# A change to a kernel

A Trainium2 kernel in raw Bass. Each change is traced through the code before it is run; then its result is given, and at the end why.

## The inputs

The reference program's inputs, by name, type and shape:

~~~text
L0_attn_u: float32 [8, 512, 128]
L0_attn_W_in: float32 [1064, 128]
L0_attn_conv_w: float32 [288, 1, 4]
L0_attn_conv_b: float32 [288]
L0_attn_dt_bias: float32 [8]
L0_attn_A_log: float32 [8]
L0_attn_D_param: float32 [8]
L0_attn_ln_gamma: float32 [256]
L0_attn_ln_beta: float32 [256]
L0_attn_W_gate: float32 [256, 256]
L0_attn_b_gate: float32 [256]
L0_attn_W_out: float32 [128, 512]
L0_ffn_shared_up: float32 [2, 64, 128]
L0_ffn_shared_down: float32 [2, 128, 64]
L0_ffn_routed_up: float32 [16, 64, 128]
L0_ffn_routed_down: float32 [16, 128, 64]
L0_ffn_router_w: float32 [16, 128]
L1_attn_Wq: float32 [128, 128]
L1_attn_bq: float32 [128]
L1_attn_Wk: float32 [128, 128]
L1_attn_bk: float32 [128]
L1_attn_Wv: float32 [128, 128]
L1_attn_bv: float32 [128]
L1_attn_Wo: float32 [128, 128]
L1_attn_bo: float32 [128]
L1_attn_g1: float32 [128]
L1_attn_b1: float32 [128]
L1_attn_W1: float32 [128, 512]
L1_attn_c1: float32 [512]
L1_attn_W2: float32 [512, 128]
L1_attn_c2: float32 [128]
L1_attn_g2: float32 [128]
L1_attn_b2: float32 [128]
L1_ffn_gate_w: float32 [8, 128]
L1_ffn_gate_b: float32 [8]
L1_ffn_w1: float32 [8, 512, 128]
L1_ffn_b1: float32 [8, 512]
L1_ffn_w2: float32 [8, 128, 512]
L1_ffn_b2: float32 [8, 128]
~~~

## The kernel

This version passes the check below. Parts that the changes do not touch are left out, as marked.

~~~python
from contextlib import ExitStack
import numpy as np
import concourse.bass as bass
from concourse import mybir
F32 = mybir.dt.float32
BF16 = mybir.dt.bfloat16
ALU = mybir.AluOpType
ACT = mybir.ActivationFunctionType
AXX = mybir.AxisListType.X
P = 128
BATCH, SEQ = 8, 512
TILES = SEQ // P
NT = BATCH * TILES
EPS = 1e-5
HEADS, HDIM, NSTATE, INNER, TAPS = 8, 32, 16, 256, 4
# ... lines 16 to 19 left out
GROUPS = 4
KEYS = 3 * WIN
FFN = 512
EXP1, EDIM1 = 8, 512
# ... lines 24 to 31 left out
    at, out = 0, {}
    for name, width in layout:
# ... lines 34 to 36 left out
def wait(eng, sem, value):
    if isinstance(value, int) and value <= 0:
        return
    eng.wait_ge(sem, value)
# ... lines 41 to 44 left out
def over_sequences(eng, body):
    body(0)
    with eng.Fori(1, BATCH) as n:
        body(n)
class Core:
    def __init__(self, nc, ctx):
        self.nc, self.ctx = nc, ctx
    def sb(self, name, shape, dt=F32):
        t = self.ctx.enter_context(self.nc.sbuf_tensor(name, shape, dt))
        return t
    def sem(self, name):
        return self.ctx.enter_context(self.nc.semaphore(name))
def norm_phase(nc, core, tag, x, x_loaded, w_small, n_small, n_exp, bias_row, logits, top8, xn_tokens):
    with ExitStack() as ctx:
        sb = lambda name, shape, dt=F32: ctx.enter_context(nc.sbuf_tensor(tag + name, shape, dt))
        sem = lambda name: ctx.enter_context(nc.semaphore(tag + name))
# ... lines 61 to 123 left out
            def _(pool):
                def sequence(n):
                    pool.wait_ge(mv_done, TILES * n + TILES)
                    wait(pool, xn_done, TILES * n)
                    nc.gpsimd.tensor_tensor(var_eps[:, :], mean_var[:, :, 1], core.eps[:, 0:TILES], ALU.add).then_inc(vareps_done, 1)
                    pool.wait_ge(vareps_done, n + 1)
                    nc.gpsimd.tensor_tensor(rstd[:, :], var_eps[:, :], core.minus_half[:, 0:TILES], ALU.pow).then_inc(rstd_done, 1)
                pool.wait_ge(core.params_in, core.params_count)
                over_sequences(pool, sequence)
# ... lines 133 to 154 left out
            def _(act):
                def sequence(n):
                    for c in range(TILES):
                        t = n * TILES + c
                        act.wait_ge(turned, t + 1)
                        wait(act, small_mm, t - TILES + 1)
                        nc.scalar.activation(xnT_tile[:, c, :], ps_turn[c % 2][:, 0:P], ACT.Copy).then_inc(xnT_done, 1)
                        nc.scalar.activation(core.xnT[:, bass.ds(t * P, P)], ps_turn[c % 2][:, 0:P], ACT.Copy).then_inc(xnT_done, 1)
                        if xn_tokens is not None:
                            nc.scalar.activation(xn_tokens[:, bass.ds(t * P, P)], xn[:, c, :], ACT.Copy).then_inc(xnT_done, 1)
                over_sequences(act, sequence)
def routing0_phase(nc, core, logits, top8, dt_bias, a_log):
    with ExitStack() as ctx:
        sb = lambda name, shape, dt=F32: ctx.enter_context(nc.sbuf_tensor("r0_" + name, shape, dt))
        sem = lambda name: ctx.enter_context(nc.semaphore("r0_" + name))
# ... lines 170 to 237 left out
            def _(act):
                act.wait_ge(dve_step, 1)
                nc.scalar.activation(one_plus[:, :, :], pre[:, :, :], ACT.Abs).then_inc(abs_done, 1)
                act.wait_ge(abs_done, 1)
                nc.scalar.activation(small_exp[:, :, :], one_plus[:, :, :], ACT.Exp, scale=-1.0).then_inc(act_ready, 1)
                nc.scalar.activation(a_exp[:, :], a_log, ACT.Exp).then_inc(act_ready, 1)
                act.wait_ge(dve_step, 2)
                nc.scalar.activation(shifted[:, :, :], shifted[:, :, :], ACT.Exp).then_inc(act_ready, 1)
                act.wait_ge(dve_step, 10)
                nc.scalar.activation(log_1p[:, :, :], one_plus[:, :, :], ACT.Ln).then_inc(act_ready, 1)
                act.wait_ge(sums_copied, 2)
                nc.scalar.activation(core.exp_cum[:, :, :], core.cum[:, :, :], ACT.Exp).then_inc(act_ready, 1)
                nc.scalar.activation(flat(core.exp_total), core.bank[1][:, 0:NT * HEADS], ACT.Exp).then_inc(act_ready, 1)
                nc.scalar.activation(core.w_end[:, :, :], core.w_end[:, :, :], ACT.Exp).then_inc(act_ready, 1)
            @block.tensor
            def _(pe):
                pe.wait_ge(decay_ready, 1)
                nc.tensor.matmul(core.bank[0][:, 0:NT * HEADS], core.upper[:, :], flat(decay), start=True, stop=True).then_inc(sums_ready, 1)
                nc.tensor.matmul(core.bank[1][:, 0:NT * HEADS], core.ones[:, :], flat(decay), start=True, stop=True).then_inc(sums_ready, 1)
def experts0_phase(nc, core, w_up, w_down):
    with ExitStack() as ctx:
        sb = lambda name, shape, dt=F32: ctx.enter_context(nc.sbuf_tensor("m0_" + name, shape, dt))
        sem = lambda name: ctx.enter_context(nc.semaphore("m0_" + name))
# ... lines 261 to 263 left out
        up_done, gelu_done, gates_in, spread_done, gated_done, down_done, added = (
# ... lines 265 to 270 left out
        with nc.Block() as block:
# ... lines 272 to 308 left out
            def _(act):
                def sequence(n):
                    for m in range(UPS):
                        act.wait_ge(up_done, n * UPS + m + 1)
                        if m == 0:
                            wait(act, down_done, (n - 1) * UPS + 1)
                            out = gated[:, 0, :]
                        else:
                            wait(act, gated_done, n * ROUTED + m - 2)
                            out = hidden[:, (m - 1) % 2, :]
                        nc.scalar.activation(out, ps_up[m % 3][:, :], ACT.Gelu).then_inc(gelu_done, 1)
                over_sequences(act, sequence)
            @block.gpsimd
            def _(pool):
                def sequence(n):
                    for m in range(1, UPS):
                        wait(pool, spread_done, n * ROUTED + m - 2)
                        nc.gpsimd.tensor_copy(
                            gates[:, (m - 1) % 2, :, :].rearrange("p c (e u) -> p c e u", e=2),
                            core.gates0[:, bass.ds(n * TILES, TILES), 2 * (m - 1):2 * m].unsqueeze(3).to_broadcast(
                                [P, TILES, 2, EDIM0])).then_inc(gates_in, 1)
                over_sequences(pool, sequence)
            @block.vector
            def _(dve):
                def add(n):
                    dve.wait_ge(down_done, (n + 1) * UPS)
                    here = core.x[:, bass.ds(n * SEQ, SEQ)]
# ... lines 336 to 347 left out
def skip_phase(nc, core, w_zx, w_out):
    with ExitStack() as ctx:
        sb = lambda name, shape, dt=F32: ctx.enter_context(nc.sbuf_tensor("sk_" + name, shape, dt))
        sem = lambda name: ctx.enter_context(nc.semaphore("sk_" + name))
        silu = sb("silu", [P, 2, SEQ])
        skip = sb("skip", [P, 2, SEQ])
        in_done, silu_done, skip_done, out_done, added = (
# ... lines 355 to 357 left out
        with nc.Block() as block:
# ... lines 359 to 382 left out
            def _(act):
                def sequence(n):
                    for k in range(2):
                        act.wait_ge(in_done, 4 * n + 2 * k + 1)
                        wait(act, skip_done, 2 * (n - 1) + k + 1)
                        nc.scalar.activation(silu[:, k, :], ps_in[2 * k][:, :], ACT.Silu).then_inc(silu_done, 1)
                over_sequences(act, sequence)
            @block.vector
            def _(dve):
                def add(n):
                    dve.wait_ge(out_done, n + 1)
                    here = core.x[:, bass.ds(n * SEQ, SEQ)]
                    nc.vector.tensor_tensor(here, ps_out[:, :], here, ALU.add).then_inc(added, 1)
                def sequence(n):
                    wait(dve, out_done, n)
# ... lines 398 to 405 left out
def conv_phase(nc, core, w_xbc, conv_w, conv_b):
    with ExitStack() as ctx:
        sb = lambda name, shape, dt=F32: ctx.enter_context(nc.sbuf_tensor("cv_" + name, shape, dt))
        sem = lambda name: ctx.enter_context(nc.semaphore("cv_" + name))
# ... lines 410 to 415 left out
        pads_zero, in_done, first_tap, taps_done, silu_done, turned, kept = (
            sem("pads_zero"), sem("in_done"), sem("first_tap"), sem("taps_done"), sem("silu_done"), sem("turned"), sem("kept"))
        ps_in = core.bank[0:3]
        ps_turn = core.bank[3:5]
        with nc.Block() as block:
            @block.tensor
            def _(pe):
                def project(n):
                    for m in range(3):
                        wait(pe, first_tap, 3 * (n - 1) + m + 1)
                        nc.tensor.matmul(ps_in[m][:, :], w_xbc[:, m * P:(m + 1) * P],
                                         core.xnT[:, bass.ds(n * SEQ, SEQ)], start=True, stop=True).then_inc(in_done, 1)
# ... lines 428 to 488 left out
def ssm_phase(nc, core, w_gate, w_out, gamma, beta, b_gate, d_param):
    with ExitStack() as ctx:
        sb = lambda name, shape, dt=F32: ctx.enter_context(nc.sbuf_tensor("ss_" + name, shape, dt))
        sem = lambda name: ctx.enter_context(nc.semaphore("ss_" + name))
# ... lines 493 to 516 left out
        s = type("Sems", (), {k: sem(k) for k in names.split()})
# ... lines 518 to 521 left out
        HALF = HEADS // 2
# ... lines 523 to 525 left out
        with nc.Block() as block:
            @block.gpsimd
            def _(pool):
                def prepare(n, c):
# ... lines 530 to 538 left out
                    wait(pool, s.y_done, t - 1)
# ... lines 540 to 557 left out
                def steps(n):
                    for c in range(TILES):
                        if live(n, c, 0):
                            prepare(n, c)
                        if live(n, c, 2):
                            root(*back(n, c, 2))
# ... lines 564 to 566 left out
            def _(pe):
# ... lines 568 to 603 left out
                def gate(n):
                    pe.wait_ge(s.yT_done, 2 * TILES * (n + 1))
                    pe.wait_ge(s.added, n + 1)
# ... lines 607 to 611 left out
                def out(n):
# ... lines 613 to 618 left out
                    last.then_inc(s.out_done, 1)
                def steps(n):
                    for c in range(TILES):
                        if live(n, c, 0):
                            chunk(n, c)
                        ready = c == TILES - 1 and live(n, 0, 1)
                        if ready:
                            gate(n - 1)
                        if live(n, c, 1):
                            outputs(*back(n, c, 1))
                        if ready:
                            out(n - 1)
                        if live(n, c, 3):
                            turn(*back(n, c, 3))
                pe.sem_inc(s.out_done, 1)
# ... lines 634 to 637 left out
            def _(act):
                def exponentials(n, c):
                    t = tile(n, c)
                    for half in range(2):
                        act.wait_ge(s.diff_done, 2 * t + half + 1)
                        here = mix[:, half * HALF:(half + 1) * HALF, :]
                        nc.scalar.activation(here, here, ACT.Exp).then_inc(s.exp_done, 1)
# ... lines 645 to 652 left out
                def squash(n):
                    act.wait_ge(s.out_done, n + 1)
# ... lines 655 to 658 left out
                def steps(n):
                    for c in range(TILES):
                        if live(n, c, 0):
                            exponentials(n, c)
                        if c == TILES - 1 and live(n, 0, 1):
                            squash(n - 1)
                        if live(n, c, 3):
                            keep(*back(n, c, 3))
# ... lines 667 to 670 left out
            def _(dve):
                dve.sem_inc(s.added, 1)
                nc.vector.tensor_scalar(half_bias[:, :], b_gate, 0.5, None, ALU.mult).then_inc(s.halves_ready, 1)
                nc.vector.tensor_scalar(half_out[:, :], w_out[:, 2 * P:4 * P], 0.5, None, ALU.mult).then_inc(s.halves_ready, 1)
                def differences(n, c):
                    t = tile(n, c)
                    for half in range(2):
                        wait(dve, s.weights_done, 2 * (t - 1) + half + 1)
                        dve.wait_ge(s.spread_done, 2 * t + half + 1)
                        here = core.cum[:, bass.ds(t, 1), half * HALF:(half + 1) * HALF].rearrange("p o h -> p (o h)")
                        nc.vector.tensor_tensor(mix[:, half * HALF:(half + 1) * HALF, :],
                                                ps_spread[half][:, :].rearrange("p (h t) -> p h t", h=HALF),
                                                here.unsqueeze(2).to_broadcast([P, HALF, P]), ALU.subtract).then_inc(s.diff_done, 1)
# ... lines 684 to 686 left out
                def update_state(n, c):
# ... lines 688 to 694 left out
                    nc.vector.tensor_tensor(new.rearrange("p (h d) -> p h d", h=HEADS), old.rearrange("p (h d) -> p h d", h=HEADS),
                                            fade.unsqueeze(2).to_broadcast([NSTATE, HEADS, HDIM]), ALU.mult).then_inc(s.scaled_done, 1)
                    dve.wait_ge(s.scaled_done, 2 * n + c)
                    nc.vector.tensor_tensor(new, ps_state[0:NSTATE, 0:INNER], new, ALU.add).then_inc(s.state_done, 1)
                def finish(n, c):
                    t = tile(n, c)
                    b = c % 2
                    here = y[:, b, :]
# ... lines 703 to 705 left out
                    if c:
                        fade = core.exp_cum[:, bass.ds(t, 1), :].rearrange("p o h -> p (o h)")
                        nc.vector.tensor_tensor(here.rearrange("p (h d) -> p h d", h=HEADS),
                                                ps_y[:, INNER:2 * INNER].rearrange("p (h d) -> p h d", h=HEADS),
                                                fade.unsqueeze(2).to_broadcast([P, HEADS, HDIM]), ALU.mult).then_inc(s.inter_done, 1)
                        dve.wait_ge(s.inter_done, 6 * n + 2 * c - 1)
                        nc.vector.tensor_tensor(here, here, x_d[:, b, :], ALU.add).then_inc(s.inter_done, 1)
                        dve.wait_ge(s.inter_done, 6 * n + 2 * c)
                        nc.vector.tensor_tensor(here, ps_y[:, 0:INNER], here, ALU.add).then_inc(s.y_free, 1)
                    else:
                        nc.vector.tensor_tensor(here, ps_y[:, 0:INNER], x_d[:, b, :], ALU.add).then_inc(s.y_free, 1)
                    dve.wait_ge(s.y_free, t + 1)
                    nc.vector.bn_stats(stats[:, b, :], here).then_inc(s.y_done, 1)
                    dve.wait_ge(s.y_done, t + 1)
# ... lines 720 to 743 left out
                def add(n):
                    dve.wait_ge(s.out_done, n + 2)
                    here = core.x[:, bass.ds(n * SEQ, SEQ)]
                    nc.vector.tensor_tensor(here, ps_out[:, :], here, ALU.add).then_inc(s.added, 1)
# ... lines 748 to 767 left out
def attention_phase(nc, core, wq, wk, wv, bq, bk, bv, head_mask, same_head, one_hot, key_mask):
    with ExitStack() as ctx:
        sb = lambda name, shape, dt=F32: ctx.enter_context(nc.sbuf_tensor("at_" + name, shape, dt))
        sem = lambda name: ctx.enter_context(nc.semaphore("at_" + name))
        STEPS = TILES * GROUPS
        BT = P // WIN
        RING = 4
# ... lines 775 to 788 left out
        s = type("Sems", (), {k: sem(k) for k in names.split()})
# ... lines 790 to 810 left out
        with nc.Block() as block:
            @block.gpsimd
            def _(pool):
                half = q_spread[:, 2:4, :, :, :]
                nc.gpsimd.memset(half.rearrange("p g b h q -> p (g b h q)"), 0.0).then_inc(s.cleared, 1)
                def repeat_tokens(n, j):
                    t = TILES * n + j
                    wait(pool, s.v_mm, t - TILES + 1 if isinstance(n, int) else TILES * (n - 1) + j + 1)
                    wait(pool, s.q_done, GROUPS * (t - 1))
                    nc.gpsimd.tensor_copy(x_rep[:, j * BT:(j + 1) * BT, :, :],
                                          core.xnT[:, bass.ds(t * P, P)].rearrange("p (b q) -> p b q", q=WIN)
                                          .unsqueeze(2).to_broadcast([P, BT, GROUPS, WIN])).then_inc(s.x_ready, 1)
                def spread_queries(n, j):
                    pool.wait_ge(s.q_rows_done, TILES * n + j + 1)
                    wait(pool, s.score_mm, STEPS * n + GROUPS * (j - 3))
                    pool.wait_ge(s.x_ready, min(TILES * n + j + 2, NT) if isinstance(n, int) else TILES * n + j + 2)
                    for g in range(GROUPS):
                        rows = slice(WIN * g, WIN * g + WIN)
                        all_heads = [WIN, BT, GROUPS, WIN]
                        wait(pool, s.q_done, GROUPS * (TILES * n + j) + g)
                        nc.gpsimd.tensor_tensor(
# ... lines 832 to 837 stand in the diff
                            repeat_tokens(n, j)
# ... lines 839 to 846 stand in the diff
                sp.dma_start(kT[:, :, :].rearrange("p g k -> p (g k)"), key_mask).then_inc(s.keys_in, 16)
            @block.tensor
            def _(pe):
                def keys_queries(n, j):
                    t = TILES * n + j
# ... lines 852 to 862 left out
                def scores(n, u):
# ... lines 864 to 866 left out
                    if g == 0:
                        pe.wait_ge(s.q_done, GROUPS * (TILES * n + j + 1))
# ... lines 869 to 896 left out
                def steps(n):
                    for u in range(STEPS):
                        if tile := tile_due(n, u, 0):
                            keys_queries(*tile)
                        if tile := tile_due(n, u, VALUES):
                            values(*tile)
                        if step := step_due(n, u, SCORES):
                            scores(*step)
                        if step := step_due(n, u, WEIGH):
                            weigh_values(*step)
# ... lines 907 to 910 left out
            def _(act):
                def keys_queries(n, j):
                    t = TILES * n + j
                    act.wait_ge(s.kq_mm, t + 1)
                    wait(act, s.score_mm, STEPS * n + GROUPS * (j - 2))
# ... lines 916 to 919 left out
                    wait(act, s.q_done, GROUPS * (t - 1))
                    nc.scalar.activation(q_rows[:, j % 2, :], ps_kq[:, P:2 * P], ACT.Identity, bias=bq).then_inc(s.q_rows_done, 1)
                def exponential(n, u):
                    act.wait_ge(s.diff_done, n * STEPS + u + 1)
                    here = probs[:, u % RING, :]
                    nc.scalar.activation(here, here, ACT.Exp).then_inc(s.exp_done, 1)
                def pack(n, j):
                    t = TILES * n + j
                    act.wait_ge(s.pv_mm, GROUPS * (t + 1))
# ... lines 929 to 936 left out
                def final(n, j):
                    t = TILES * n + j
                    act.wait_ge(s.attended_done, t + 2)
                    nc.scalar.activation(core.xnT[:, bass.ds(t * P, P)], attended[:, j % 2, :], ACT.Identity, bias=bv).then_inc(s.final_done, 1)
                def steps(n):
                    for u in range(STEPS):
                        if tile := tile_due(n, u, 0):
                            keys_queries(*tile)
                        if step := step_due(n, u, SCORES):
                            exponential(*step)
                        if tile := tile_due(n, u, PACK):
                            pack(*tile)
                        if tile := tile_due(n, u, FINAL):
                            final(*tile)
                act.sem_inc(s.final_done, 1)
                act.wait_ge(s.keys_in, 16)
                act.wait_ge(s.cleared, 2)
# ... lines 954 to 958 left out
            def _(dve):
                dve.wait_ge(core.params1_in, core.params1_count)
                nc.vector.memset(q_spread[:, 0:2, :, :, :].rearrange("p g b h q -> p (g b h q)"), 0.0).then_inc(s.cleared, 1)
                dve.wait_ge(s.cleared, 2)
# ... lines 963 to 966 left out
                nc.vector.tensor_copy(v_ones[:, :, WIN:], heads.to_broadcast([P, BLOCKS * GROUPS, WIN])).then_inc(s.set_up, 1)
                def values(n, j):
                    t = TILES * n + j
                    dve.wait_ge(s.v_mm, t + 1)
                    wait(dve, s.pv_mm, STEPS * n + GROUPS * (j - 2))
                    nc.vector.tensor_tensor(v_ones[:, j * STEPS:(j + 1) * STEPS, 0:WIN], ps_v[:, :].rearrange("k (a d) -> k a d", d=WIN),
                                            heads.to_broadcast([P, STEPS, WIN]), ALU.mult).then_inc(s.v_done, 1)
# ... lines 974 to 1000 left out
                def steps(n):
                    for u in range(STEPS):
                        if tile := tile_due(n, u, VALUES_OUT):
                            values(*tile)
                        if step := step_due(n, u, SCORES):
                            maximum(*step)
                        if step := step_due(n, u, TURN):
                            turn(*step)
                        if step := step_due(n, u, SCORES):
                            differences(*step)
                        if tile := tile_due(n, u, DIVIDE):
                            divide(*tile)
                over_sequences(dve, steps)
                steps(BATCH)
def mlp_phase(nc, core, wo, w_f1, w_f2, c1, bo, g1, b1, c2, g2, b2):
    with ExitStack() as ctx:
        sb = lambda name, shape, dt=F32: ctx.enter_context(nc.sbuf_tensor("ml_" + name, shape, dt))
        sem = lambda name: ctx.enter_context(nc.semaphore("ml_" + name))
# ... lines 1019 to 1032 left out
        s = type("Sems", (), {k: sem(k) for k in names.split()})
        raw_done, stats_done, mv_done, vareps_done, rstd_done, norm_done = (
            [sem(f"{k}{i}") for i in range(2)] for k in ("raw_done", "stats_done", "mv_done", "vareps_done", "rstd_done", "norm_done"))
# ... lines 1036 to 1039 left out
        here = lambda t, n: t[:, bass.ds(n * SEQ, SEQ)].rearrange("p (c d) -> p c d", c=TILES)
        with nc.Block() as block:
            @block.gpsimd
            def _(pool):
                def inputs(n):
                    wait(pool, s.wo_mm, n)
                    nc.gpsimd.tensor_copy(aT[:, :], core.xnT[:, bass.ds(n * SEQ, SEQ)]).then_inc(s.a_ready, 1)
                    wait(pool, raw_done[0], n)
                    nc.gpsimd.tensor_copy(base[:, :, :], here(core.xn2, n)).then_inc(s.base_part, 1)
# ... lines 1049 to 1072 left out
                def steps(n):
                    if live(n, 0, 0):
                        inputs(n)
                        root(n, 0)
                        scale_h(n)
                    if live(n, 0, 1):
                        root(n - 1, 1)
                        finish(n - 1)
# ... lines 1081 to 1109 left out
                def steps(n):
                    if live(n, 0, 0):
                        project(n)
                    if live(n, 0, 1):
                        mlp(n - 1)
# ... lines 1115 to 1117 left out
            def _(act):
                def steps(n):
                    act.wait_ge(s.turned, n + 1)
                    nc.scalar.activation(hT[:, :], ps_turn[:, :], ACT.Copy).then_inc(s.hT_done, 1)
                    wait(act, s.f2_mm, n)
                    for m in range(HID):
                        act.wait_ge(s.f1_mm, HID * n + m + 1)
                        nc.scalar.activation(hidden[:, m, :], ps_f1[m % 2][:, :], ACT.Gelu_apprx_tanh,
                                             bias=c1[:, m:m + 1]).then_inc(s.gelu_done, 1)
                over_sequences(act, steps)
            @block.vector
            def _(dve):
# ... lines 1130 to 1150 left out
                def second(n):
# ... lines 1152 to 1158 left out
                    nc.vector.tensor_tensor(here(core.x, n), here(core.x, n), raw[1][:, :, :], ALU.add).then_inc(s.added, 1)
                    dve.wait_ge(s.added, n + 1)
                def steps(n):
                    if live(n, 0, 0):
                        first(n)
                    if live(n, 0, 1):
# ... lines 1165 to 1171 stand in the diff
        at_w1, n_w1 = columns(W1)
        at_c1, n_c1 = columns(C1)
        at_r1, n_r1 = columns(R1)
        w1 = lsb("w1", [P, n_w1])
        c1 = lsb("c1", [P, n_c1 + GROUPS + 2 * WIN])
        r1 = lsb("r1", [P, n_r1])
        core.xn2 = lsb("xn2", [P, NT * P])
        logits = lsb("logits1", [P, NT, EXP1])
        top8 = lsb("top1", [P, NT, 8])
        core.params1_in, core.params1_count = lsem("params1_in"), 48
        W = lambda name: w1[:, at_w1[name][0]:at_w1[name][1]]
        C = lambda name: c1[:, at_c1[name][0]:at_c1[name][1]]
        R = lambda name: r1[:, at_r1[name][0]:at_r1[name][1]]
        with nc.Block() as block:
            @block.sync
            def _(sp):
                sp.dma_start(w1[:, :], ins["w1"]).then_inc(core.params1_in, 16)
# ... lines 1189 to 1200 stand in the diff
    key_mask = np.zeros((GROUPS, WIN, GROUPS, BLOCKS + 2, WIN), np.float32)
    for g in range(GROUPS):
        for which, r in enumerate([r for r in range(GROUPS) if r != g]):
            for blk in range(which, BLOCKS, 3):
                key_mask[r, :, g, blk] = np.where((key >= query) & (blk > 0), 0.0, -1e30)
                key_mask[r, :, g, blk + 2] = np.where((key <= query) & (blk < BLOCKS - 1), 0.0, -1e30)
    head_mask = ((channel[:, None] // AHD) % GROUPS == np.arange(GROUPS)) / np.sqrt(AHD)
# ... lines 1208 to 1221 left out
SLOTS = NT + EXP1 - 1
HID1 = EDIM1 // P
RING = 3
def places_phase(nc, core, logits, top8):
    with ExitStack() as ctx:
        sb = lambda name, shape, dt=F32: ctx.enter_context(nc.sbuf_tensor("pl_" + name, shape, dt))
        sem = lambda name: ctx.enter_context(nc.semaphore("pl_" + name))
# ... lines 1229 to 1232 left out
        before = sb("before", [P, EXP1, NT])
        over = sb("over", [P, EXP1, NT])
        tiles_of = sb("tiles_of", [P, EXP1])
        tiles_to = sb("tiles_to", [P, EXP1])
        start = sb("start", [P, EXP1])
        passed = sb("passed", [P, SLOTS, EXP1])
        slot_e = sb("slot_e", [P, SLOTS])
        place = sb("place", [P, NT])
        dve_step, chosen_done, counted = sem("dve_step"), sem("chosen_done"), sem("counted")
        flat = lambda t: t[:, :, :].rearrange("p a b -> p (a b)")
# ... lines 1243 to 1248 stand in the diff
            @block.vector
            def _(dve):
                count = [0]
                def step(ins):
                    count[0] += 1
# ... lines 1254 to 1259 stand in the diff
                nc.vector.scalar_tensor_tensor(flat(chosen), flat(order), 1.0, flat(chosen), ALU.is_le, ALU.mult).then_inc(chosen_done, 1)
                dve.wait_ge(counted, 2)
                step(nc.vector.tensor_copy(counts[:, :, :], core.bank[1][:, 0:NT * EXP1].rearrange("p (t e) -> p e t", e=EXP1)))
                scan(flat(before), core.restart32, flat(counts))
                step(tt(over[:, :, :], before[:, :, NT - 1:NT].to_broadcast([P, EXP1, NT]),
                        core.multiples.unsqueeze(1).to_broadcast([P, EXP1, NT]), ALU.is_gt))
                step(nc.vector.tensor_reduce(tiles_of[:, :], over[:, :, :], AXX, ALU.add))
                step(tt(before[:, :, :], before[:, :, :], counts[:, :, :], ALU.subtract))
                scan(tiles_to[:, :], core.ones[:, 0:EXP1], tiles_of[:, :])
                step(tt(start[:, :], tiles_to[:, :], tiles_of[:, :], ALU.subtract))
                step(nc.vector.tensor_scalar(start[:, :], start[:, :], float(P), None, ALU.mult))
                step(tt(before[:, :, :], before[:, :, :], start[:, :].unsqueeze(2).to_broadcast([P, EXP1, NT]), ALU.add))
                step(tt(order[:, :, :], core.bank[0][:, 0:NT * EXP1].rearrange("p (t e) -> p t e", e=EXP1),
                        before[:, :, :].rearrange("p e t -> p t e"), ALU.add))
                step(tt(order[:, :, :], order[:, :, :], chosen[:, :, :], ALU.mult))
                step(nc.vector.tensor_reduce(place[:, :], order[:, :, :], AXX, ALU.add))
                step(nc.vector.tensor_copy(core.place[:, :], place[:, :]))
                step(tt(passed[:, :, :], core.slot_numbers.unsqueeze(2).to_broadcast([P, SLOTS, EXP1]),
                        tiles_to[:, :].unsqueeze(1).to_broadcast([P, SLOTS, EXP1]), ALU.is_ge))
# ... lines 1279 to 1296 stand in the diff
        sem = lambda name: ctx.enter_context(nc.semaphore("e1_" + name))
        x = sb("x", [P, RING, P])
        xT = sb("xT", [P, RING, P])
        up = sb("up", [P, RING, EDIM1])
        hT = sb("hT", [P, RING, EDIM1])
        y = sb("y", [P, RING, P])
        names = "x_turned xT_done up_mm up_done up_turned hT_done down_mm y_done"
        s = type("Sems", (), {k: sem(k) for k in names.split()})
        x_in = [sem(f"x_in{u}") for u in range(RING)]
        y_out = [sem(f"y_out{u}") for u in range(RING)]
        ps_x, ps_up, ps_h, ps_y = core.bank[0], core.bank[1:4], core.bank[4:7], core.bank[7]
        ROUNDS = SLOTS // RING
        expert_of = lambda eng, slot: eng.value_load(core.slot_expert[0:1, bass.ds(slot, 1)], min_val=0, max_val=EXP1 - 1)
        def going(r, u, lag):
            return not isinstance(r, int) or 0 <= r * RING + u - lag < SLOTS
        def rounds(eng, body):
            body(0)
            body(1)
            with eng.Fori(2, ROUNDS) as r:
                body(r)
# ... lines 1317 to 1336 stand in the diff
                    slot = r * RING + u
                    pe.wait_ge(x_in[u], 16 * (r + 1))
                    wait(pe, s.xT_done, slot)
                    nc.tensor.transpose(ps_x[:, 0:P], x[:, u, :], core.ident).then_inc(s.x_turned, 1)
                def widen(r, u):
                    slot = r * RING + u
                    e = expert_of(pe, slot)
                    pe.wait_ge(s.xT_done, slot + 1)
                    wait(pe, s.up_done, slot - RING + 1)
                    nc.tensor.matmul(ps_up[u][:, :], xT[:, u, :], w_up[:, bass.ds(e * EDIM1, EDIM1)], start=True, stop=True).then_inc(s.up_mm, 1)
                def turn_up(r, u):
                    slot = r * RING + u
                    pe.wait_ge(s.up_done, slot + 1)
                    wait(pe, s.hT_done, slot - RING + 1)
# ... lines 1351 to 1353 left out
                def narrow(r, u):
                    slot = r * RING + u
                    e = expert_of(pe, slot)
                    pe.wait_ge(s.hT_done, slot + 1)
                    if not isinstance(slot, int) or slot:
                        pe.wait_ge(s.y_done, slot + 1)
                    for k in range(HID1):
                        last = nc.tensor.matmul(ps_y[:, 0:P], hT[:, u, k * P:(k + 1) * P], w_down[:, bass.ds((e * HID1 + k) * P, P)],
                                                start=(k == 0), stop=(k == HID1 - 1))
                    last.then_inc(s.down_mm, 1)
                def steps(r):
                    for u in range(RING):
# ... lines 1366 to 1371 stand in the diff
            def _(act):
                def steps(r):
                    for u in range(RING):
                        if going(r, u, 0):
                            slot = r * RING + u
                            act.wait_ge(s.x_turned, slot + 1)
                            wait(act, s.up_mm, slot - RING + 1)
                            nc.scalar.activation(xT[:, u, :], ps_x[:, 0:P], ACT.Copy).then_inc(s.xT_done, 1)
                        if going(r, u, 2):
                            q, v = r + (u - 2) // RING, (u - 2) % RING
                            slot = q * RING + v
                            act.wait_ge(s.up_turned, slot + 1)
                            wait(act, s.down_mm, slot - RING + 1)
                            nc.scalar.activation(hT[:, v, :], ps_h[v][:, :], ACT.Relu).then_inc(s.hT_done, 1)
                rounds(act, steps)
                steps(ROUNDS)
# ... lines 1388 to 1393 stand in the diff
                    dve.wait_ge(s.up_mm, slot + 1)
                    wait(dve, s.up_turned, slot - RING + 1)
                    nc.vector.tensor_tensor(up[:, u, :], ps_up[u][:, :], b_up[:, bass.ds(e * EDIM1, EDIM1)], ALU.add).then_inc(s.up_done, 1)
                def bias_down(r, u):
                    slot = r * RING + u
                    e = expert_of(dve, slot)
                    dve.wait_ge(s.down_mm, slot + 1)
                    if not isinstance(r, int) or r:
                        wait(dve, y_out[u], 16 * r)
                    nc.vector.tensor_tensor(y[:, u, :], ps_y[:, 0:P], b_down[:, bass.ds(e * P, P)], ALU.add).then_inc(s.y_done, 1)
                def steps(r):
                    for u in range(RING):
                        if going(r, u, 1):
                            bias_up(r + (u - 1) // RING, (u - 1) % RING)
                        if going(r, u, 3):
# ... lines 1409 to 1468 stand in the diff
    multiples = np.zeros(width)
    multiples[:NT] = np.arange(NT) * P
    return {
        "more_consts": np.concatenate([np.triu(np.ones((P, P)), 1), row(np.arange(width) % EXP1 != 0, width),
                                       row(np.arange(width) % NT != 0, width), row(multiples, width), row(np.arange(SLOTS), SLOTS)],
                                      1).astype(np.float32),
        "w_up1": a["L1_ffn_w1"].transpose(2, 0, 1).reshape(P, -1),
        "w_down1": a["L1_ffn_w2"].transpose(0, 2, 1).reshape(EXP1 * HID1, P, P).transpose(1, 0, 2).reshape(P, -1),
        "b_up1": a["L1_ffn_b1"].reshape(-1),
# ... lines 1478 to 1480 left out
def build(nc, ins, out, last_phase=99):
    with ExitStack() as ctx:
        core = Core(nc, ctx)
        sb, sem = core.sb, core.sem
        core.banks = ctx.enter_context(nc.psum_tensor("banks", [P, 8, 512], F32))
        core.bank = [core.banks[:, i, :] for i in range(8)]
        core.x = sb("x", [P, NT * P])
        core.xnT = sb("xnT", [P, NT * P])
# ... lines 1489 to 1492 left out
        c0 = sb("c0", [P, n_c0])
        r0 = sb("r0", [P, n_r0])
        consts = sb("consts", [P, 4 * P])
        core.ident, core.upper, core.ones = consts[:, 0:P], consts[:, P:2 * P], consts[:, 2 * P:3 * P]
        core.minus_half, core.eps = consts[:, 3 * P:3 * P + 64], consts[:, 3 * P + 64:4 * P]
# ... lines 1498 to 1504 stand in the diff
        R = lambda name: r0[:, at_r0[name][0]:at_r0[name][1]]
        x_rows = ins["x"].rearrange("b (c p) d -> p (b c) d", p=P)
        out_rows = out.rearrange("b (c p) d -> p (b c) d", p=P)
        def load_x(sp, n):
            sp.dma_start(core.x[:, n * SEQ:(n + 1) * SEQ].rearrange("p (c d) -> p c d", d=P),
                         x_rows[:, n * TILES:(n + 1) * TILES, :]).then_inc(x_in[min(n, 1)], 16)
        with nc.Block() as block:
            @block.sync
            def _(sp):
                load_x(sp, 0)
                sp.dma_start(consts[:, :], ins["consts"]).then_inc(core.params_in, 16)
                sp.dma_start(core.restart[:, :], ins["restart"]).then_inc(core.params_in, 16)
                sp.dma_start(c0[:, :], ins["c0"]).then_inc(core.params_in, 16)
                sp.dma_start(r0[:, :], ins["r0"].partition_broadcast(P)).then_inc(core.params_in, 16)
                sp.dma_start(w0[:, :], ins["w0"]).then_inc(core.params_in, 16)
                for n in range(1, BATCH):
                    load_x(sp, n)
        with ExitStack() as layer:
            lsb = lambda name, shape, dt=F32: layer.enter_context(nc.sbuf_tensor(name, shape, dt))
# ... lines 1524 to 1529 left out
            with ExitStack() as routing:
                logits = routing.enter_context(nc.sbuf_tensor("logits0", [P, NT, EXP0 + HEADS], F32))
                top8 = routing.enter_context(nc.sbuf_tensor("top0", [P, NT, 8], F32))
                norm_phase(nc, core, "n0_", core.x, x_in, W("w_small0"), EXP0 + HEADS, EXP0, None, logits, top8, None)
                routing0_phase(nc, core, logits, top8, R("dt_bias"), R("a_log"))
            if last_phase >= 1:
                experts0_phase(nc, core, W("w_up0"), W("w_down0"))
            if last_phase >= 2:
                skip_phase(nc, core, W("w_zx"), W("w_out"))
            if last_phase >= 3:
                core.x_tokens = lsb("x_tokens", [P, NT, INNER + NSTATE])
                core.b_rows = lsb("b_rows", [NSTATE, 2, NT * P])
# ... lines 1542 to 1548 stand in the diff
                for n in range(BATCH):
                    sp.dma_start(out_rows[:, n * TILES:(n + 1) * TILES, :],
                                 core.x[:, n * SEQ:(n + 1) * SEQ].rearrange("p (c d) -> p c d", d=P)).then_inc(out_done, 16)
                sp.wait_ge(out_done, 16 * BATCH)
def kernel(**inputs):
    import concourse.bacc as bacc
    from concourse.bass_utils import run_bass_kernel_spmd
    a = {k: np.asarray(v) for k, v in inputs.items()}
    def pack(layout, parts):
        cols, width = columns(layout)
# ... lines 1559 to 1593 left out
    ins = {k[3:]: nc.dram_tensor(k, v.shape, mybir.dt.from_np(v.dtype), kind="ExternalInput").ap() for k, v in arrays.items()}
# ... lines 1595 to 1598 left out
~~~

## The check

Each version is built for the chip and then run in the instruction-level simulator with its race detector on. The run must end, and the outputs must be finite and agree with the reference within bounds. A version can fail by a data race, a semaphore race, a deadlock, NaN or inf, wrong values, a read of memory that it has not written, or a refusal by the build. The simulator fills memory that was never written with NaN and refuses most reads of bytes that still belong to an earlier tile. The race detector takes semaphore waits and drains, with what follows from them, as order. Queue order serves between TensorE's matmuls and transposes, except in the row-tile case below; on another engine it does not order a compute instruction's write after an earlier compute instruction's read, whatever the distance. It also counts as data races, when nothing orders them, two engines on one PSUM bank and 32-partition quadrant, reads included; two matmuls from different row tiles of one tiling mode into one bank and quadrant; and two Pool instructions in which different Q7 cores both read or both write the same 16 partitions, the cores being counted from each operand's start partition. A wait on an engine's compute instruction covers its earlier compute instructions. Most reads of SBUF or PSUM bytes last written under another tensor's name are refused, padding included.

## Change 1, to the kernel above

~~~diff
--- before.py
+++ after.py
@@ -832,6 +832,8 @@
                             q_spread[rows, g, j * BT:(j + 1) * BT, :, :],
                             q_rows[rows, j % 2, :].rearrange("p (b q) -> p b q", q=WIN).unsqueeze(2).to_broadcast(all_heads),
                             head_mask[rows, :].unsqueeze(1).unsqueeze(3).to_broadcast(all_heads), ALU.mult).then_inc(s.q_done, 1)
+                SENDING = 4
+                A_TILE = NT // (SENDING * TILES)
                 def steps(n):
                     for j in range(TILES):
                         if live(n, j, 0):
@@ -839,8 +841,20 @@
                         if live(n, j, 1):
                             if isinstance(n, int) and n == 0 and j == 1:
                                 pool.wait_ge(s.set_up, 5)
+                            if isinstance(n, int):
+                                pool.wait_ge(core.scattered, 16 * A_TILE * (n * TILES + j))
                             spread_queries(*back(n, j, 1))
-                over_sequences(pool, steps)
+                        if isinstance(n, int) and n < SENDING:
+                            if n == 0 and j == 0:
+                                pool.wait_ge(core.cleared, 16)
+                            wait(pool, s.q_done, GROUPS * (n * TILES + j))
+                            for i in range(A_TILE):
+                                scatter_tile(nc, core, (n * TILES + j) * A_TILE + i)
+                for n in range(SENDING):
+                    steps(n)
+                pool.wait_ge(core.scattered, 16 * NT)
+                with pool.Fori(SENDING, BATCH) as n:
+                    steps(n)
                 spread_queries(BATCH - 1, TILES - 1)
             @block.sync
             def _(sp):
@@ -1165,7 +1179,7 @@
                         second(n - 1)
                 over_sequences(dve, steps)
                 steps(BATCH)
-def layer1(nc, core, ins, last_phase):
+def layer1(nc, core, ins, out_rows):
     with ExitStack() as layer:
         lsb = lambda name, shape, dt=F32: layer.enter_context(nc.sbuf_tensor(name, shape, dt))
         lsem = lambda name: layer.enter_context(nc.semaphore(name))
@@ -1189,12 +1203,15 @@
                 sp.dma_start(c1[:, :], ins["c1"]).then_inc(core.params1_in, 16)
                 sp.dma_start(r1[:, :], ins["r1"].partition_broadcast(P)).then_inc(core.params1_in, 16)
                 sp.wait_ge(core.params1_in, 48)
+        routing1(nc, core, ins, layer, logits, top8)
         norm_phase(nc, core, "n1_", core.x, None, W("w_small1"), EXP1, EXP1, R("gate_b"), logits, top8, core.xn2)
+        places_phase(nc, core, logits, top8)
         attention_phase(nc, core, W("wq"), W("wk"), W("wv"), C("bq"), C("bk"), C("bv"), c1[:, n_c1:n_c1 + GROUPS],
                         c1[:, n_c1 + GROUPS:n_c1 + GROUPS + WIN], c1[:, n_c1 + GROUPS + WIN:], ins["key_mask"])
+        experts1_load(nc, core, ins, layer)
         mlp_phase(nc, core, W("wo"), W("w_f1"), W("w_f2"), C("c1"), R("bo"), R("g1"), R("b1"), R("c2"), R("g2"), R("b2"))
-        if last_phase >= 6:
-            experts1(nc, core, ins, layer, logits, top8)
+        experts1_phase(nc, core, core.sorted_x, core.sorted_y, *core.expert_weights)
+        gather_phase(nc, core, out_rows)
 def layer1_arrays(a, pack, slices):
     channel = np.arange(P)
     query, key = np.arange(WIN)[:, None], np.arange(WIN)[None, :]
@@ -1243,6 +1260,7 @@
         with nc.Block() as block:
             @block.tensor
             def _(pe):
+                pe.wait_ge(core.more_in, 16)
                 pe.wait_ge(chosen_done, 1)
                 nc.tensor.matmul(core.bank[0][:, 0:NT * EXP1], core.strict, flat(chosen), start=True, stop=True).then_inc(counted, 1)
                 nc.tensor.matmul(core.bank[1][:, 0:NT * EXP1], core.ones, flat(chosen), start=True, stop=True).then_inc(counted, 1)
@@ -1254,6 +1272,7 @@
                     ins.then_inc(dve_step, 1)
                     dve.wait_ge(dve_step, count[0])
                 tt = nc.vector.tensor_tensor
+                dve.wait_ge(core.more_in, 16)
                 scan = lambda out, keep, data: step(nc.vector.tensor_tensor_scan(out, keep, data, 0.0, ALU.mult, ALU.add))
                 step(tt(chosen[:, :, :], logits[:, :, :], top8[:, :, 0:1].to_broadcast(E), ALU.is_equal))
                 scan(flat(order), core.restart8, flat(chosen))
@@ -1279,18 +1298,6 @@
                 step(nc.vector.tensor_reduce(slot_e[:, :], passed[:, :, :], AXX, ALU.add))
                 step(nc.vector.tensor_scalar(slot_e[:, :], slot_e[:, :], float(EXP1 - 1), None, ALU.min))
                 step(nc.vector.tensor_copy(core.slot_expert[:, :], slot_e[:, :]))
-def scatter_phase(nc, core, sorted_x):
-    with ExitStack() as ctx:
-        scattered = ctx.enter_context(nc.semaphore("scattered"))
-        with nc.Block() as block:
-            @block.gpsimd
-            def _(pool):
-                pool.wait_ge(core.cleared, 16)
-                for t in range(NT):
-                    nc.gpsimd.indirect_dma_start(
-                        out=sorted_x, out_offset=bass.IndirectOffsetOnAxis(ap=core.place[:, t:t + 1], axis=0),
-                        in_=core.xn2[:, t * P:(t + 1) * P], in_offset=None).then_inc(scattered, 16)
-                pool.wait_ge(scattered, 16 * NT)
 def experts1_phase(nc, core, sorted_x, sorted_y, w_up, w_down, b_up, b_down):
     with ExitStack() as ctx:
         sb = lambda name, shape, dt=F32: ctx.enter_context(nc.sbuf_tensor("e1_" + name, shape, dt))
@@ -1317,20 +1324,24 @@
         with nc.Block() as block:
             @block.sync
             def _(sp):
+                sp.wait_ge(core.scattered, 16 * NT)
                 def steps(r):
                     for u in range(RING):
                         if going(r, u, 0):
                             slot = r * RING + u
                             wait(sp, s.x_turned, slot - RING + 1)
                             sp.dma_start(x[:, u, :], sorted_x[bass.ds(slot * P, P), :]).then_inc(x_in[u], 16)
-                        if going(r, u, RING):
-                            slot = (r - 1) * RING + u
-                            sp.wait_ge(s.y_done, slot + 2)
-                            sp.dma_start(sorted_y[bass.ds(slot * P, P), :], y[:, u, :]).then_inc(y_out[u], 16)
                 rounds(sp, steps)
-                steps(ROUNDS)
+            @block.gpsimd
+            def _(pool):
+                def steps(r):
+                    for u in range(RING):
+                        slot = r * RING + u
+                        pool.wait_ge(s.y_done, slot + 2)
+                        pool.dma_start(sorted_y[bass.ds(slot * P, P), :], y[:, u, :]).then_inc(y_out[u], 16)
+                rounds(pool, steps)
                 for u in range(RING):
-                    sp.wait_ge(y_out[u], 16 * ROUNDS)
+                    pool.wait_ge(y_out[u], 16 * ROUNDS)
             @block.tensor
             def _(pe):
                 def turn(r, u):
@@ -1366,6 +1377,7 @@
                         for lag, what in ((0, turn), (1, widen), (2, turn_up), (3, narrow)):
                             if going(r, u, lag):
                                 what(r + (u - lag) // RING, (u - lag) % RING)
+                pe.wait_ge(core.experts_in, 16 * 4)
                 rounds(pe, steps)
                 steps(ROUNDS)
             @block.scalar
@@ -1388,6 +1400,7 @@
             @block.vector
             def _(dve):
                 dve.sem_inc(s.y_done, 1)
+                dve.wait_ge(core.experts_in, 16 * 4)
                 def bias_up(r, u):
                     slot = r * RING + u
                     e = expert_of(dve, slot)
@@ -1409,60 +1422,72 @@
                             bias_down(r - 1, u)
                 rounds(dve, steps)
                 steps(ROUNDS)
-def gather_phase(nc, core, sorted_y):
+def gather_phase(nc, core, out_rows):
     with ExitStack() as ctx:
         gathered = [ctx.enter_context(nc.semaphore(f"gathered{n}")) for n in range(BATCH)]
+        added, out_done = ctx.enter_context(nc.semaphore("added")), ctx.enter_context(nc.semaphore("out_done"))
         with nc.Block() as block:
             @block.gpsimd
             def _(pool):
                 for t in range(NT):
                     nc.gpsimd.indirect_dma_start(
-                        out=core.xn2[:, t * P:(t + 1) * P], out_offset=None, in_=sorted_y,
+                        out=core.xn2[:, t * P:(t + 1) * P], out_offset=None, in_=core.sorted_y,
                         in_offset=bass.IndirectOffsetOnAxis(ap=core.place[:, t:t + 1], axis=0)).then_inc(gathered[t // TILES], 16)
             @block.vector
             def _(dve):
                 for n in range(BATCH):
                     here = slice(n * SEQ, (n + 1) * SEQ)
                     dve.wait_ge(gathered[n], 16 * TILES)
-                    nc.vector.tensor_tensor(core.x[:, here], core.x[:, here], core.xn2[:, here], ALU.add)
-def experts1(nc, core, ins, layer, logits, top8):
+                    nc.vector.tensor_tensor(core.x[:, here], core.x[:, here], core.xn2[:, here], ALU.add).then_inc(added, 1)
+            @block.sync
+            def _(sp):
+                for n in range(BATCH):
+                    sp.wait_ge(added, n + 1)
+                    sp.dma_start(out_rows[:, n * TILES:(n + 1) * TILES, :],
+                                 core.x[:, n * SEQ:(n + 1) * SEQ].rearrange("p (c d) -> p c d", d=P)).then_inc(out_done, 16)
+                sp.wait_ge(out_done, 16 * BATCH)
+def routing1(nc, core, ins, layer, logits, top8):
     lsb = lambda name, shape, dt=F32: layer.enter_context(nc.sbuf_tensor(name, shape, dt))
-    w_up = lsb("w_up1", [P, EXP1 * EDIM1])
-    w_down = lsb("w_down1", [P, EXP1 * EDIM1])
-    b_up = lsb("b_up1", [P, EXP1 * EDIM1])
-    b_down = lsb("b_down1", [P, EXP1 * P])
     more = lsb("more_consts", [P, P + 3 * NT * EXP1 + SLOTS])
     zeros = lsb("zeros", [P, P])
     core.place = lsb("place", [P, NT], mybir.dt.uint32)
     core.slot_expert = lsb("slot_expert", [P, SLOTS], mybir.dt.int32)
-    loaded, zero_set = layer.enter_context(nc.semaphore("experts_in")), layer.enter_context(nc.semaphore("zero_set"))
+    core.more_in, zero_set = layer.enter_context(nc.semaphore("more_in")), layer.enter_context(nc.semaphore("zero_set"))
     core.cleared = layer.enter_context(nc.semaphore("cleared"))
-    sorted_x = nc.dram_tensor("sorted_x", (SLOTS * P, P), F32, kind="Internal").ap()
-    sorted_y = nc.dram_tensor("sorted_y", (SLOTS * P, P), F32, kind="Internal").ap()
+    core.scattered = layer.enter_context(nc.semaphore("scattered"))
+    core.sorted_x = nc.dram_tensor("sorted_x", (SLOTS * P, P), F32, kind="Internal").ap()
+    core.sorted_y = nc.dram_tensor("sorted_y", (SLOTS * P, P), F32, kind="Internal").ap()
     with nc.Block() as block:
         @block.vector
         def _(dve):
             nc.vector.memset(zeros[:, :], 0.0).then_inc(zero_set, 1)
         @block.sync
         def _(sp):
-            sp.dma_start(more[:, :], ins["more_consts"]).then_inc(loaded, 16)
+            sp.dma_start(more[:, :], ins["more_consts"]).then_inc(core.more_in, 16)
             sp.wait_ge(zero_set, 1)
-            sp.dma_start(sorted_x.rearrange("(s p) d -> p s d", p=P), zeros[:, :].unsqueeze(1).to_broadcast([P, SLOTS, P])).then_inc(core.cleared, 16)
-            sp.dma_start(w_up[:, :], ins["w_up1"]).then_inc(loaded, 16)
-            sp.dma_start(w_down[:, :], ins["w_down1"]).then_inc(loaded, 16)
-            sp.dma_start(b_up[:, :], ins["b_up1"].partition_broadcast(P)).then_inc(loaded, 16)
-            sp.dma_start(b_down[:, :], ins["b_down1"].partition_broadcast(P)).then_inc(loaded, 16)
-            sp.wait_ge(loaded, 80)
+            sp.dma_start(core.sorted_x.rearrange("(s p) d -> p s d", p=P),
+                         zeros[:, :].unsqueeze(1).to_broadcast([P, SLOTS, P])).then_inc(core.cleared, 16)
     core.strict = more[:, 0:P]
     width = NT * EXP1
     core.restart8 = more[:, P:P + width]
     core.restart32 = more[:, P + width:P + 2 * width]
     core.multiples = more[:, P + 2 * width:P + 2 * width + NT]
     core.slot_numbers = more[:, P + 3 * width:P + 3 * width + SLOTS]
-    places_phase(nc, core, logits, top8)
-    scatter_phase(nc, core, sorted_x)
-    experts1_phase(nc, core, sorted_x, sorted_y, w_up, w_down, b_up, b_down)
-    gather_phase(nc, core, sorted_y)
+def scatter_tile(nc, core, t):
+    nc.gpsimd.indirect_dma_start(
+        out=core.sorted_x, out_offset=bass.IndirectOffsetOnAxis(ap=core.place[:, t:t + 1], axis=0),
+        in_=core.xn2[:, t * P:(t + 1) * P], in_offset=None).then_inc(core.scattered, 16)
+def experts1_load(nc, core, ins, layer):
+    lsb = lambda name, shape, dt=F32: layer.enter_context(nc.sbuf_tensor(name, shape, dt))
+    widths = {"w_up1": EXP1 * EDIM1, "w_down1": EXP1 * EDIM1, "b_up1": EXP1 * EDIM1, "b_down1": EXP1 * P}
+    core.expert_weights = [lsb(name, [P, width]) for name, width in widths.items()]
+    core.experts_in = layer.enter_context(nc.semaphore("experts_in"))
+    with nc.Block() as block:
+        @block.sync
+        def _(sp):
+            for name, to in zip(widths, core.expert_weights):
+                source = ins[name].partition_broadcast(P) if name.startswith("b_") else ins[name]
+                sp.dma_start(to[:, :], source).then_inc(core.experts_in, 16)
 def experts1_arrays(a):
     row = lambda v, n: np.broadcast_to(np.asarray(v, np.float32), (P, n))
     width = NT * EXP1
@@ -1498,7 +1523,7 @@
         core.spare = sb("spare", [P, 1])
         core.restart = sb("restart", [P, NT * EXP0])
         x_in = [sem("x_in_first"), sem("x_in_rest")]
-        core.params_in, out_done = sem("params_in"), sem("out_done")
+        core.params_in, out_done = sem("params_in"), sem("x_out_done")
         core.params_count = 16 * 5
         W = lambda name: w0[:, at_w0[name][0]:at_w0[name][1]]
         C = lambda name: c0[:, at_c0[name][0]:at_c0[name][1]]
@@ -1542,7 +1567,8 @@
                 conv_phase(nc, core, W("w_xbc"), C("conv_w"), C("conv_b"))
                 ssm_phase(nc, core, W("w_gate"), W("w_out"), C("gamma"), C("beta"), C("b_gate"), R("d_param"))
         if last_phase >= 4:
-            layer1(nc, core, ins, last_phase)
+            layer1(nc, core, ins, out_rows)
+            return
         with nc.Block() as block:
             @block.sync
             def _(sp):
~~~

### Trace

1. The hunks, in order.
- Attention Pool: unrolls n = 0..3, adds `scatter_tile` calls, and waits on `core.scattered`, `core.cleared` and `s.q_done`.
- `layer1`: new call order (`routing1`, norm, places, attention, `experts1_load`, mlp, experts, gather).
- `places_phase`: `core.more_in` waits on PE and DVE.
- `scatter_phase`: removed.
- `experts1_phase`: SP waits on `core.scattered`; stores move from SP to Pool; PE and DVE wait on `core.experts_in`.
- `gather_phase`: adds `added`, `out_done` and output DMAs.
- `routing1`, `scatter_tile` and `experts1_load` replace `experts1`.
- `build`: renames a semaphore and returns early.

2. Constants: NT = 32, TILES = 4, SENDING = 4, so A_TILE = 32 // 16 = 2. SLOTS = 32 + 8 - 1 = 39, RING = 3, ROUNDS = 13, and 13 × 3 = 39. With k = 4n + j, k runs 0..15 in the unrolled part and step k sends tiles 2k and 2k+1. The last step, k = 15, sends 30 and 31. All 32 tiles go out once.

3. Can the `scattered` waits be met by the wrong increments? Before the spread at step k, the issued scatters number 2k, worth 32k, and the wait is `16 * A_TILE * (n * TILES + j)` = 32k. At k = 1 this is 32 after two DMAs; at k = 7 it is 224 after 14; at k = 15 it is 480 after 30. Each wait equals everything issued so far. The Trainium skill warns that DMAs sharing a semaphore can fill a partial count; none of these waits is partial. After the unrolled part the wait is 512 for all 32.

4. Do scatters and spreads meet on different Q7 cores? `spread_queries` works on `rows = slice(WIN * g, WIN * g + WIN)`, so its cores are counted from partition 32g, while the scatter's offsets and `repeat_tokens` start at partition 0. Scatter after spread: `wait(pool, s.q_done, GROUPS * (n * TILES + j))`. At k the spreads done cover tiles 0..k-1, giving 4k increments, and the wait is 4k. At k = 0 the value is 0 and no spread has been issued. Spread after scatter: the 32k wait, and 512 before the dynamic loop. Scatter against `repeat_tokens`: both start at partition 0 across 128 partitions, so core mapping agrees. Both directions are closed.

5. Does unrolling n = 1..3 break the other waits? `repeat_tokens` uses t - TILES + 1 for an integer, which equals 4(n-1) + j + 1 of the register form. For spread at (n, 0), `back` gives tile 4n - 1; its x_ready wait is 4n + 1, met by `repeat_tokens(n, 0)` just before it. At n = 4 in the loop, j = 0 spreads tile 15 with q_done 60; the unrolled steps spread tiles 0..14, which is 60. The tail call spreads tile 31. The bodies of `live` and `back` are left out; their use is the same form with n integer. No cycle appears: the added waits depend on DMA completions and on Pool's own earlier work.

6. Who writes what the scatter reads? `core.xn2` is written by ACT in `norm_phase` through `xn_tokens`; `core.place` by `step(nc.vector.tensor_copy(core.place...))`, whose `step` waits. Both blocks end before attention's block. Printed attention lines write `core.xnT` in `final`, not xn2; mlp's `inputs` reads xn2. DRAM `sorted_x` is zeroed by an SP DMA that increments `core.cleared`, and Pool waits for 16 at k = 0 before its first scatter. The zero fill reads `zeros`, set by DVE and waited through `zero_set`; it lives in `layer`, so nothing reuses it.

7. `more` is now loaded without a wait in `routing1`. Its readers: PE reads `core.strict`, DVE reads restart8, restart32, multiples and slot_numbers. `pe.wait_ge(core.more_in, 16)` precedes the matmuls and `dve.wait_ge(core.more_in, 16)` precedes the first scan. Width is 128 + 3·256 + 39 = 935 columns on both sides.

8. `experts1_load` allocates after attention's stack closes, so the weights may take attention's bytes. The DMAs are issued in a later block. Four DMAs give 64; PE and DVE wait for 64 before any use. The `widths` order is up, down, b_up, b_down, matching the parameters; ACT and Pool do not read them. The full tensors are written, so no old name's bytes remain. They now overlap mlp in time: 3 × 16 KiB + 4 KiB = 52 KiB. mlp's full list is left out and the total cannot be formed; the visible buffers (x, xnT and xn2 at 16 KiB each, hidden and similar) are modest beside the roughly 208 KiB the Trainium skill gives as usable.

9. Expert SP stream: it waits 512 on `scattered`, which carries `cleared` through Pool's wait, then loads slot by slot. `x_turned` ≥ slot - 2 frees x[:, u]: slot 3 waits 1, slot 38 waits 36. Without stores, `steps(ROUNDS)` would load nothing, since `going(13, u, 0)` is false at 39.

10. Pool stores: `y_done` starts at 1, so slot + 2 means bias_down of that slot finished. Slot 0 waits 2, slot 38 waits 40; 39 additions plus 1 is 40. DVE's rewrite of y[:, u] at round r waits `y_out[u]` 16r, which is the earlier r stores. One store per u is outstanding. Pool ends by waiting 16 × 13 on each, covering every sorted_y write before gather. Is a plain store on Pool legal? Its operands are SBUF and DRAM, with no cast, and SWDGE carries such copies. The removed SP tail wait is thus replaced.

11. Gather: Pool reads sorted_y into xn2 after scatter and mlp reads are finished. DVE waits 64 for each sequence's four DMAs and increments `added`; SP waits n + 1 and stores; the last wait is 128 for eight stores. `return` skips the old output block, so output is written once. `out_done` is a different name from `x_out_done`; the other phases' semaphores carry prefixes.

12. Weighing: no candidate survives. The riskiest new access is the scatter interleaved with partition-shifted Pool instructions, closed by `wait(pool, s.q_done, GROUPS * (n * TILES + j))` and `pool.wait_ge(core.scattered, ...)`. What remains is the hidden space sum and hidden mlp lines. The forecast is a pass.

Verdict before the run: it passes the check (chance of passing: 82 in 100).

### Result

The version passed the check.

## Why change 1 passed

A near version failed with a data race:

~~~text
RaceCondition: Serialization hazard (Pool instruction with Q7 core 2 reading SBUF partitions 32-47 then Pool instruction with Q7 core 0 reading SBUF partitions 32-47): the earlier instruction completes at semaphore $171 >= 64 and engine Pool has only waited for $171 >= 0 when the current instruction issues; two Q7 cores both reading, or both writing, the same 16 SBUF partitions at the same time can corrupt data and hang the Pool engine (seen on trn2 hardware). Make the Pool engine wait for the earlier instruction's completion before it issues the current one.
Earlier instruction:
[cut]
~~~

From that version to this one:

~~~diff
--- before.py
+++ after.py
@@ -834,11 +834,7 @@
                             head_mask[rows, :].unsqueeze(1).unsqueeze(3).to_broadcast(all_heads), ALU.mult).then_inc(s.q_done, 1)
                 SENDING = 4
+                A_TILE = NT // (SENDING * TILES)
                 def steps(n):
                     for j in range(TILES):
-                        if isinstance(n, int) and n < SENDING:
-                            if n == 0 and j == 0:
-                                pool.wait_ge(core.cleared, 16)
-                            for i in range(NT // (SENDING * TILES)):
-                                scatter_tile(nc, core, (n * TILES + j) * NT // (SENDING * TILES) + i)
                         if live(n, j, 0):
                             repeat_tokens(n, j)
@@ -846,7 +842,16 @@
                             if isinstance(n, int) and n == 0 and j == 1:
                                 pool.wait_ge(s.set_up, 5)
+                            if isinstance(n, int):
+                                pool.wait_ge(core.scattered, 16 * A_TILE * (n * TILES + j))
                             spread_queries(*back(n, j, 1))
+                        if isinstance(n, int) and n < SENDING:
+                            if n == 0 and j == 0:
+                                pool.wait_ge(core.cleared, 16)
+                            wait(pool, s.q_done, GROUPS * (n * TILES + j))
+                            for i in range(A_TILE):
+                                scatter_tile(nc, core, (n * TILES + j) * A_TILE + i)
                 for n in range(SENDING):
                     steps(n)
+                pool.wait_ge(core.scattered, 16 * NT)
                 with pool.Fori(SENDING, BATCH) as n:
                     steps(n)
~~~

The easiest place to break was Pool's queue, where indirect scatters now sit between the `spread_queries` instructions. The scatter reads operands that start at partition 0, while `spread_queries` works on `rows = slice(WIN * g, WIN * g + WIN)`. The same 16 partitions therefore fall to different Q7 cores. By the check's rule, and the message, the earlier instruction must be waited for. The Trainium skill agrees that consecutive Pool instructions are no barrier between cores.

The near version sent two tiles at the top of each j and had none of the three waits that the diff adds. At n = 0, j = 1 it had issued four scatters, 4 × 16 = 64, before spreading tile 0. The message says core 2 then core 0 read partitions 32-47, with `$171 >= 64` needed and only 0 waited for. That is likely the fourth scatter against the g = 1 spread.

Here `pool.wait_ge(core.scattered, 16 * A_TILE * (n * TILES + j))` precedes each unrolled spread, and scatters follow it. At step k it asks 32k, exactly the 2k scatters issued. `pool.wait_ge(core.scattered, 16 * NT)`, 512, covers the dynamic loop. The opposite order is held by `wait(pool, s.q_done, GROUPS * (n * TILES + j))`: 4k, all spreads of tiles 0 to k - 1.

On a chip. No chip run of this version is shown, and a pass in the simulator leaves that open.

The trace in hindsight. Steps 3 and 4 decided it: the 32k and 4k waits equal all scatters and all spread increments issued by then, and 512 closes the loop entry. The near run confirms the scatter-before-spread half; the spread-before-scatter half without its `q_done` wait was not run alone. Step 5 used `live` and `back`, whose bodies are left out, and step 8 could not form the space total; the pass settles that the build had room and that the check found no fault there.

To carry over. When indirect DMAs are interleaved on Pool with compute on partition-shifted slices, check for a completion wait in both directions, and count that each wait covers every earlier instruction with a different start partition, including at the entry to a following loop.
